# A change to a kernel

A Trainium2 kernel in raw Bass. Each change is traced through the code before it is run; then its result is given, and at the end why.

## The inputs

From the reference program:

~~~python
kernel_name = 'mk_adj_resnorm_d2_adj_256_b71803'
_drawn_inputs = setup_inputs
def setup_inputs(seed: int = 0):
    np.random.seed(seed)
    _w = jnp.asarray
    def _rec_inputs():
        import jax
        import jax.numpy as jnp
        _gk = jax.random.key(seed)
        x = -0.000929 + 1 * jax.random.normal(jax.random.fold_in(_gk, 1), (8192, 256), jnp.float32)
        _a = jax.random.bernoulli(jax.random.fold_in(_gk, 2), 0.00195312, (8192, 8192))
        _a = jnp.logical_or(_a, jnp.swapaxes(_a, -1, -2))
        _a = jnp.logical_or(_a, jnp.eye(8192, dtype=bool))
        _af = _a.astype(jnp.float32)
        _af = _af * jax.random.uniform(jax.random.fold_in(_gk, 3), (8192, 8192), jnp.float32, 0.05, 5.41998)
        adj = _af
        return x, adj
    x, adj = _rec_inputs()
    def _L0_gnn_setup():
        import jax, jax.numpy as jnp
        import numpy as np
        N = 4096
        IN_DIM = 256
        H = 4
        D = 64
        NEG_SLOPE = 0.2
        key = jax.random.key(seed)
        k_h, k_adj, k_zero, k_W, k_a = jax.random.split(key, 5)
        h = jax.random.normal(k_h, (N, IN_DIM), dtype=jnp.float32)
        adj = jax.random.normal(k_adj, (N, N), dtype=jnp.float32)
        keep = jax.random.uniform(k_zero, (N, N)) >= 0.3
        adj_bias = jnp.where(keep, adj, 0.0)
        W = jax.random.normal(k_W, (IN_DIM, H * D), dtype=jnp.float32) * 0.05
        a = jax.random.normal(k_a, (H, 2 * D), dtype=jnp.float32) * 0.05
        return {'h': h, 'adj_bias': adj_bias, 'W': W, 'a': a}
    _L0_gnn_all = _L0_gnn_setup()
    _L0_gnn_in = {k: v for k, v in _L0_gnn_all.items() if k in ('W', 'a', )}
    del _L0_gnn_all
    def _L1_gnn_setup():
        import jax, jax.numpy as jnp
        import numpy as np
        N = 8192
        D = 256
        DENSITY = 0.02
        key = jax.random.key(seed)
        k1, k2, k3, k4 = jax.random.split(key, 4)
        inputs = jax.random.normal(k1, (N, D), dtype=jnp.float32)
        vals = jax.random.uniform(k2, (N, N), dtype=jnp.float32, minval=0.1, maxval=1.0)
        mask = jax.random.uniform(k3, (N, N), dtype=jnp.float32) < DENSITY
        adj = jnp.where(mask, vals, 0.0)
        H_v = 0.1 * jax.random.normal(k4, (D, 1), dtype=jnp.float32)
        return {'inputs': inputs, 'adj': adj, 'H_v': H_v}
    _L1_gnn_all = _L1_gnn_setup()
    _L1_gnn_in = {k: v for k, v in _L1_gnn_all.items() if k in ('H_v', )}
    del _L1_gnn_all
    return {
        "x": x,
        "adj": adj,
        "L0_gnn_W": _L0_gnn_in["W"],
        "L0_gnn_a": _L0_gnn_in["a"],
        "L1_gnn_H_v": _L1_gnn_in["H_v"],
    }
def setup_inputs(seed=0):
    import zlib
    import numpy as np
    out = dict(_drawn_inputs(seed))
    spreads = {}
    factors = {}
    for name, (base, spread) in spreads.items():
        noise = np.random.default_rng([zlib.crc32(name.encode()), seed]).standard_normal(out[name].shape)
        drawn = base * np.exp(spread * noise) if base else spread * noise
        out[name] = jnp.asarray(drawn.astype(out[name].dtype))
    for name, factor in factors.items():
        out[name] = (out[name] * factor).astype(out[name].dtype)
    return out
~~~

## The kernel

This version passes the check below. Parts that the changes do not touch are left out, as marked.

~~~python
import numpy as np
import concourse.bass as bass
from concourse import mybir
from contextlib import ExitStack
F32 = mybir.dt.float32
I32 = mybir.dt.int32
ALU = mybir.AluOpType
ACT = mybir.ActivationFunctionType
AX = mybir.AxisListType
P = 128
N = 8192
D = 256
H = 4
DH = D // H
T = N // P
HC = DH + 1
KC = D // P
EPS = 1e-5
SLOPE = 0.2
HIDDEN = -3.0e38
SEEN = -1.0e38
class Shared:
    def __init__(self, nc, ctx):
        def sb(name, shape, dt=F32):
            return ctx.enter_context(nc.sbuf_tensor(name, shape, dt))
        self.ident = sb("ident", [P, P])
        self.neg_half = sb("neg_half", [P, 1])
        self.wx = sb("wx", [P, KC, D + 2 * H])
        self.hv = sb("hv", [P, D])
        self.E = sb("E", [P, T, 2 * H])
        self.S = sb("S", [P, T])
# ... lines 32 to 37 stand in the diff
            return ctx.enter_context(nc.semaphore(name))
        ab = ctx.enter_context(nc.sbuf_tensor("ab", [P, KC, 2 * H], F32))
        wt = ctx.enter_context(nc.sbuf_tensor("wt", [P, KC, D], F32))
        ps_t = ctx.enter_context(nc.psum_tensor("ps_wt", [P, KC, D], F32))
        ps_a = ctx.enter_context(nc.psum_tensor("ps_wa", [P, KC, 2 * H], F32))
        ab_zero, ident_zero, ident_made = sem("ab_zero"), sem("ident_zero"), sem("ident_made")
        w_loaded, a_loaded, hv_loaded = sem("w_loaded"), sem("a_loaded"), sem("hv_loaded")
        wt_made, wt_copied, wa_made, wa_copied = sem("wt_made"), sem("wt_copied"), sem("wa_made"), sem("wa_copied")
        block = ctx.enter_context(nc.Block())
        @block.sync
        def _(sp):
            for c in range(KC):
                sp.dma_start(sh.wx[:, c, 0:D], W[c * P:(c + 1) * P, :]).then_inc(w_loaded, 16)
            sp.dma_start(sh.hv[:, :], hv.rearrange("d o -> o d").to_broadcast([P, D])).then_inc(hv_loaded, 16)
            sp.wait_ge(ab_zero, 1)
            for h in range(H):
                c, p0 = h * DH // P, h * DH % P
                for side in range(2):
                    sp.dma_start(ab[p0:p0 + DH, c, side * H + h:side * H + h + 1],
                                 a[h:h + 1, side * DH:(side + 1) * DH].rearrange("o d -> d o")).then_inc(a_loaded, 16)
            sp.wait_ge(a_loaded, 16 * 2 * H)
# ... lines 59 to 61 left out
        def _(pool):
            pool.memset(ab[:, :, :], 0.0).then_inc(ab_zero, 1)
            pool.memset(sh.neg_half[:, :], -0.5)
            pool.memset(sh.ident[:, :], 0.0).then_inc(ident_zero, 1)
            pool.wait_ge(ident_zero, 1)
            pool.affine_select(out=sh.ident[:, :], in_=sh.ident[:, :], compare_op=ALU.not_equal, fill=1.0,
                               base=0, pattern=[[-1, P]], channel_multiplier=1).then_inc(ident_made, 1)
        @block.tensor
        def _(pe):
            pe.wait_ge(ident_made, 1)
            pe.wait_ge(w_loaded, 16 * KC)
            for c in range(KC):
                for b in range(KC):
                    last = pe.transpose(ps_t[:, b, c * P:(c + 1) * P], sh.wx[:, c, b * P:(b + 1) * P], sh.ident[:, :])
            last.then_inc(wt_made, 1)
            pe.wait_ge(wt_copied, 1)
            pe.wait_ge(a_loaded, 16 * 2 * H)
            for c in range(KC):
                for b in range(KC):
                    last = pe.matmul(ps_a[:, c, :], wt[:, b, c * P:(c + 1) * P], ab[:, b, :],
                                     start=(b == 0), stop=(b == KC - 1))
            last.then_inc(wa_made, 1)
        @block.vector
        def _(dve):
            dve.wait_ge(wt_made, 1)
            dve.tensor_copy(wt[:, :, :], ps_t[:, :, :]).then_inc(wt_copied, 1)
# ... lines 88 to 103 stand in the diff
        block = ctx.enter_context(nc.Block())
        @block.sync
        def _(sp):
            with sp.Fori(0, T // U) as u:
                for k in range(2):
                    sp.wait_ge(x_used, u * 2 + (k + 1))
                    sp.dma_start(X[:, k, :, :],
                                 x[bass.ds((u * U + k * XB) * P, XB * P), :].rearrange("(t p) d -> p t d", p=P)
                                 ).then_inc(x_loaded[k], 16)
            for k in range(2):
                sp.wait_ge(x_loaded[k], 16 * T // U)
        @block.tensor
        def _(pe):
            pe.sem_inc(x_used, 2)
            def transpose_x(u, b):
                if b % XB == 0:
                    pe.wait_ge(x_loaded[b // XB], u * 16 + 16)
                pe.wait_ge(xt_copied, u * U + (b + 1))
                for c in range(KC):
                    last = pe.transpose(ps_x[b % 2][:, c * P:(c + 1) * P],
# ... lines 124 to 127 left out
            with pe.Fori(0, T // U) as u:
                transpose_x(u, 0)
                for b in range(U):
# ... lines 131 to 134 left out
                    for c in range(KC):
                        last = pe.matmul(ps_w[b % 2][:, :], xt[:, b % 2, c * P:(c + 1) * P], sh.wx[:, c, :],
# ... lines 137 to 139 left out
        def _(dve):
            dve.sem_inc(xt_copied, 2)
            with dve.Fori(0, T // U) as u:
                for b in range(U):
                    dve.wait_ge(xt_made, u * U + (b + 1))
                    dve.tensor_copy(xt[:, b % 2, :], ps_x[b % 2][:, :]).then_inc(xt_copied, 1)
        @block.scalar
        def _(act):
# ... lines 148 to 155 left out
GB = 4
NG = T // GB
def attend_pe(pe, sh, z, pt, ps_t, acc, n, rhs, z_made, zt_made, pt_copied, pt_used, acc_free, acc_made):
    def transpose_group(g):
        pe.wait_ge(pt_copied, n * NG + (g + 1))
        for b in range(GB):
            j = g * GB + b
            last = pe.transpose(ps_t[g % 2][:, b * P:(b + 1) * P], z[:, j * P:(j + 1) * P], sh.ident[:, :])
# ... lines 164 to 195 left out
def general_layer0(nc, sh, V, x, adj):
    with ExitStack() as ctx:
        def sem(name):
            return ctx.enter_context(nc.semaphore(name))
        def sb(name, shape, dt=F32):
            return ctx.enter_context(nc.sbuf_tensor(name, shape, dt))
        A = sb("g0_adj", [P, N])
        z = sb("g0_z", [P, N])
        eb = sb("g0_eb", [P, N])
        xin, agg, ex, y, out1 = (sb(f"g0_{s}", [P, D]) for s in ("x", "agg", "ex", "y", "out"))
        pt = sb("g0_pt", [P, 2, GB * P])
        neg_max, m, own, r = (sb(f"g0_{s}", [P, 1]) for s in ("nm", "m", "own", "r"))
        st, mv, s1 = sb("g0_st", [P, 6]), sb("g0_mv", [P, 2]), sb("g0_s1", [P, 1])
        ps_t = [ctx.enter_context(nc.psum_tensor(f"g0_pst{i}", [P, GB * P], F32)) for i in range(2)]
        acc = ctx.enter_context(nc.psum_tensor("g0_acc", [P, HC], F32))
        e_stored, e_ready = sem("e_stored"), sem("e_ready")
        adj_loaded, x_loaded, eb_loaded = sem("g0_adj_loaded"), sem("g0_x_loaded"), sem("g0_eb_loaded")
        tile_done, eb_used = sem("g0_tile_done"), sem("g0_eb_used")
        z_ready, z_made, zt_made, pt_copied = sem("g0_z_ready"), sem("g0_z_made"), sem("g0_zt_made"), sem("g0_pt_copied")
        pt_used, acc_free, acc_made = sem("g0_pt_used"), sem("g0_acc_free"), sem("g0_acc_made")
        low_made, ex_made, var_made, rstd_made = sem("g0_low"), sem("g0_ex"), sem("g0_var"), sem("g0_rstd")
        x1_made, x1_stored, s_made, s_stored = sem("g0_x1_made"), sem("g0_x1_stored"), sem("g0_s_made"), sem("g0_s_stored")
        block = ctx.enter_context(nc.Block())
# ... lines 219 to 287 left out
        def _(pool):
            with pool.Fori(0, T) as t:
                rstd_pool(pool, sh, mv, var_made, rstd_made, t + 1)
        @block.scalar
        def _(act):
            act.sem_inc(pt_copied, 2)
            with act.Fori(0, T) as t:
                for h in range(H):
                    attend_act(act, z, neg_max, pt, ps_t, t * H + h, z_ready, z_made, zt_made, pt_copied, pt_used)
                act.wait_ge(low_made, t + 1)
                act.activation(ex[:, :], ex[:, :], ACT.Exp).then_inc(ex_made, 1)
        @block.tensor
        def _(pe):
            pe.sem_inc(pt_used, 2)
            with pe.Fori(0, T) as t:
                for h in range(H):
                    attend_pe(pe, sh, z, pt, ps_t, acc[:, :], t * H + h, lambda j: V[:, j, h, :],
                              z_made, zt_made, pt_copied, pt_used, acc_free, acc_made)
def general_layer1(nc, sh, adj, out):
    CH = 2048
    with ExitStack() as ctx:
        def sem(name):
            return ctx.enter_context(nc.semaphore(name))
        def sb(name, shape, dt=F32):
            return ctx.enter_context(nc.sbuf_tensor(name, shape, dt))
        X1 = sb("g1_x1", [P, T, D + 1])
        A = sb("g1_adj", [P, N])
        z = sb("g1_z", [P, N])
        sbc = sb("g1_s", [P, N])
        hide = sb("g1_hide", [P, CH])
        y, out1 = sb("g1_y", [P, D]), sb("g1_out", [P, D])
        pt = sb("g1_pt", [P, 2, GB * P])
        neg_max, m, seen, r = (sb(f"g1_{s}", [P, 1]) for s in ("nm", "m", "seen", "r"))
        st, mv = sb("g1_st", [P, 6]), sb("g1_mv", [P, 2])
        ps_t = [ctx.enter_context(nc.psum_tensor(f"g1_pst{i}", [P, GB * P], F32)) for i in range(2)]
        acc = ctx.enter_context(nc.psum_tensor("g1_acc", [P, D + 1], F32))
        x1_loaded, s_loaded, adj_loaded, adj_used = sem("g1_x1"), sem("g1_s_loaded"), sem("g1_adj_loaded"), sem("g1_adj_used")
        ones_made = sem("g1_ones")
        z_ready, z_made, zt_made, pt_copied = sem("g1_z_ready"), sem("g1_z_made"), sem("g1_zt_made"), sem("g1_pt_copied")
        pt_used, acc_free, acc_made = sem("g1_pt_used"), sem("g1_acc_free"), sem("g1_acc_made")
        var_made, rstd_made, y_made, y_stored = sem("g1_var"), sem("g1_rstd"), sem("g1_y_made"), sem("g1_y_stored")
        block = ctx.enter_context(nc.Block())
        @block.sync
        def _(sp):
# ... lines 332 to 340 left out
        def _(dve):
# ... lines 342 to 369 left out
        def _(pool):
            pool.memset(X1[:, :, D:D + 1], 1.0).then_inc(ones_made, 1)
            with pool.Fori(0, T) as t:
                rstd_pool(pool, sh, mv, var_made, rstd_made, t + 1)
        @block.scalar
        def _(act):
            act.sem_inc(pt_copied, 2)
            with act.Fori(0, T) as t:
                attend_act(act, z, neg_max, pt, ps_t, t, z_ready, z_made, zt_made, pt_copied, pt_used)
        @block.tensor
        def _(pe):
            pe.sem_inc(pt_used, 2)
            pe.wait_ge(ones_made, 1)
            pe.wait_ge(x1_loaded, 16)
            with pe.Fori(0, T) as t:
                attend_pe(pe, sh, z, pt, ps_t, acc[:, :], t, lambda j: X1[:, j, :],
                          z_made, zt_made, pt_copied, pt_used, acc_free, acc_made)
def general(nc, sh, x, adj, out):
    with nc.sbuf_tensor("V_general", [P, T, H, HC], F32) as V:
        with nc.semaphore("ones_in_v") as ones_in_v, nc.Block() as block:
            @block.gpsimd
# ... lines 391 to 404 stand in the diff
    import numpy as _np
    import concourse.bacc as _bacc
    from concourse import mybir as _mybir
    from concourse.bass_utils import run_bass_kernel_spmd as _run
    nc = _bacc.Bacc("TRN2", target_bir_lowering=False, num_devices=1)
    arrays, args = {}, []
    for name in _INS:
        a = _np.ascontiguousarray(inputs[name])
        arrays[f"in_{name}_dram"] = a
        args.append(nc.dram_tensor(f"in_{name}_dram", a.shape, _mybir.dt.from_np(a.dtype), kind="ExternalInput").ap())
    for i, (shape, dtype) in enumerate(_OUTS):
        dt = _mybir.dt.from_np(_np.dtype(dtype))
# ... lines 417 to 420 left out
~~~

## The check

Each version is built for the chip and then run in the instruction-level simulator with its race detector on. The run must end, and the outputs must be finite and agree with the reference within bounds. A version can fail by a data race, a semaphore race, a deadlock, NaN or inf, wrong values, a read of memory that it has not written, or a refusal by the build. The simulator fills memory that was never written with NaN and refuses most reads of bytes that still belong to an earlier tile. The race detector takes semaphore waits and drains, with what follows from them, as order. Queue order serves between TensorE's matmuls and transposes, except in the row-tile case below; on another engine it does not order a compute instruction's write after an earlier compute instruction's read, whatever the distance. It also counts as data races, when nothing orders them, two engines on one PSUM bank and 32-partition quadrant, reads included; two matmuls from different row tiles of one tiling mode into one bank and quadrant; and two Pool instructions in which different Q7 cores both read or both write the same 16 partitions, the cores being counted from each operand's start partition. A wait on an engine's compute instruction covers its earlier compute instructions. Most reads of SBUF or PSUM bytes last written under another tensor's name are refused, padding included.

## Change 1, to the kernel above

~~~diff
--- before.py
+++ after.py
@@ -32,6 +32,7 @@
         self.x1_dram = nc.dram_tensor("x1_dram", [N, D], F32, kind="Internal").ap()
         self.s_dram = nc.dram_tensor("s_dram", [1, N], F32, kind="Internal").ap()
         self.e_dram = nc.dram_tensor("e_dram", [H, N], F32, kind="Internal").ap()
+        self.a_dram = nc.dram_tensor("a_dram", [H, N], F32, kind="Internal").ap()
 def setup(nc, sh, W, a, hv):
     with ExitStack() as ctx:
         def sem(name):
@@ -88,16 +89,16 @@
             dve.wait_ge(wa_made, 1)
             dve.tensor_copy(sh.wx[:, :, D:D + 2 * H], ps_a[:, :, :]).then_inc(wa_copied, 1)
             dve.wait_ge(wa_copied, 1)
-def project(nc, sh, V, x):
+def project(nc, sh, V, x, path):
     U = 8
     XB = 4
     with ExitStack() as ctx:
         def sem(name):
-            return ctx.enter_context(nc.semaphore(name))
-        X = ctx.enter_context(nc.sbuf_tensor("x_in", [P, 2, XB, D], F32))
-        xt = ctx.enter_context(nc.sbuf_tensor("xt", [P, 2, D], F32))
-        ps_x = [ctx.enter_context(nc.psum_tensor(f"ps_x{i}", [P, D], F32)) for i in range(2)]
-        ps_w = [ctx.enter_context(nc.psum_tensor(f"ps_w{i}", [P, D + 2 * H], F32)) for i in range(2)]
+            return ctx.enter_context(nc.semaphore(path + name))
+        X = ctx.enter_context(nc.sbuf_tensor(path + "x_in", [P, 2, XB, D], F32))
+        xt = ctx.enter_context(nc.sbuf_tensor(path + "xt", [P, 2, D], F32))
+        ps_x = [ctx.enter_context(nc.psum_tensor(f"{path}ps_x{i}", [P, D], F32)) for i in range(2)]
+        ps_w = [ctx.enter_context(nc.psum_tensor(f"{path}ps_w{i}", [P, D + 2 * H], F32)) for i in range(2)]
         x_loaded = [sem(f"x_loaded{k}") for k in range(2)]
         x_used, xt_made = sem("x_used"), sem("xt_made")
         xt_copied, wh_made, wh_copied = sem("xt_copied"), sem("wh_made"), sem("wh_copied")
@@ -391,14 +392,670 @@
             def _(pool):
                 pool.memset(V[:, :, :, DH:HC], 1.0).then_inc(ones_in_v, 1)
                 pool.wait_ge(ones_in_v, 1)
-        project(nc, sh, V, x)
+        project(nc, sh, V, x, "g_")
         general_layer0(nc, sh, V, x, adj)
     general_layer1(nc, sh, adj, out)
+SUP = 512
+NS = N // SUP
+IT = SUP // P
+CG = 8
+NGR = T // CG
+RING = 4
+MXQ = 1024
+NMX = IT * (N // MXQ)
+LIMIT = 1.0e15
+A_LIMIT = 1.0e30
+def need(eng, sem, value):
+    if not isinstance(value, int) or value > 0:
+        eng.wait_ge(sem, value)
+def gate(eng, sem, value, passed):
+    if not isinstance(value, int):
+        eng.wait_ge(sem, value)
+        eng.sem_inc(passed, 1)
+    else:
+        need(eng, sem, value)
+def factors(nc, sh, F, V):
+    with ExitStack() as ctx:
+        def sem(name):
+            return ctx.enter_context(nc.semaphore(name))
+        part_max = ctx.enter_context(nc.sbuf_tensor("f_part_max", [P, H], F32))
+        emax = ctx.enter_context(nc.sbuf_tensor("f_emax", [P, H], F32))
+        rows = ctx.enter_context(nc.sbuf_tensor("f_rows", [T, H, P], F32))
+        ps = ctx.enter_context(nc.psum_tensor("f_ps", [T, H, P], F32))
+        part_made, emax_made, shifted, exp_made = sem("f_part"), sem("f_emax_made"), sem("f_shift"), sem("f_exp")
+        rows_made, rows_copied, rows_stored, v_scaled = sem("f_rows_made"), sem("f_rows_copied"), sem("f_rows_stored"), sem("f_v")
+        block = ctx.enter_context(nc.Block())
+        @block.vector
+        def _(dve):
+            dve.tensor_reduce(part_max[:, :], sh.E[:, :, H:2 * H].rearrange("p t h -> p h t"), AX.X, ALU.max).then_inc(part_made, 1)
+            dve.wait_ge(emax_made, 1)
+            over = emax[:, :].unsqueeze(1).to_broadcast([P, T, H])
+            dve.tensor_tensor(out=F.t[:, :, :], in0=sh.E[:, :, H:2 * H], in1=over, op=ALU.subtract)
+            dve.tensor_tensor(out=F.a[:, :, :], in0=sh.E[:, :, 0:H], in1=over, op=ALU.add).then_inc(shifted, 1)
+            dve.wait_ge(exp_made, 1)
+            for t0 in range(0, T, 8):
+                dve.tensor_tensor(out=V[:, t0:t0 + 8, :, :].rearrange("p t h d -> p (t h) d"),
+                                  in0=V[:, t0:t0 + 8, :, :].rearrange("p t h d -> p (t h) d"),
+                                  in1=F.z[:, t0:t0 + 8, :].rearrange("p t h -> p (t h)").unsqueeze(2).to_broadcast([P, 8 * H, DH]),
+                                  op=ALU.mult).then_inc(v_scaled, 1)
+            dve.wait_ge(rows_made, 1)
+            dve.tensor_copy(rows[:, :, :], ps[:, :, :]).then_inc(rows_copied, 1)
+        @block.gpsimd
+        def _(pool):
+            pool.wait_ge(part_made, 1)
+            pool.partition_all_reduce(emax[:, :], part_max[:, :], P, bass.bass_isa.ReduceOp.max).then_inc(emax_made, 1)
+        @block.scalar
+        def _(act):
+            act.wait_ge(shifted, 1)
+            act.activation(F.z[:, :, :], F.t[:, :, :], ACT.Exp, scale=SLOPE).then_inc(exp_made, 1)
+            act.activation(F.t[:, :, :], F.t[:, :, :], ACT.Exp, scale=1.0 - SLOPE).then_inc(exp_made, 1)
+            act.activation(F.a[:, :, :], F.a[:, :, :], ACT.Exp, scale=1.0 - SLOPE).then_inc(exp_made, 1)
+        @block.tensor
+        def _(pe):
+            pe.wait_ge(exp_made, 3)
+            for h in range(H):
+                last = pe.transpose(ps[:, h, :], F.a[:, :, h], sh.ident[:, :])
+            last.then_inc(rows_made, 1)
+        @block.sync
+        def _(sp):
+            sp.wait_ge(rows_copied, 1)
+            sp.dma_start(sh.a_dram.rearrange("h (t p) -> t h p", p=P), rows[:, :, :]).then_inc(rows_stored, 16)
+            sp.wait_ge(rows_stored, 16)
+class Factors:
+    def __init__(self, nc, ctx):
+        self.a, self.t, self.z, self.r = (
+            ctx.enter_context(nc.sbuf_tensor(f"fac_{s}", [P, T, H], F32)) for s in "atzr")
+def fast_layer0(nc, sh, F, V, x, adj):
+    with ExitStack() as ctx:
+        def sem(name):
+            return ctx.enter_context(nc.semaphore("l0_" + name))
+        def sb(name, shape, dt=F32):
+            return ctx.enter_context(nc.sbuf_tensor("l0_" + name, shape, dt))
+        G = sb("G", [P, RING, IT, CG * P])
+        hide = sb("hide", [P, 2, CG * P])
+        mx_in = sb("mx_in", [P, MXQ])
+        ab = sb("ab", [P, H, SUP])
+        W = sb("W", [P, RING, H, SUP])
+        mx_part, mx4 = sb("mx_part", [P, NMX]), sb("mx4", [P, IT])
+        nm_next, nm = sb("nm_next", [P, IT]), sb("nm", [P, IT])
+        oT, dT = sb("oT", [P, 2, SUP]), sb("dT", [P, SUP])
+        r4, mv = sb("r4", [P, 2, H]), sb("mv", [P, 2, 4])
+        xin, agg, ex = (sb(s, [P, 2, D]) for s in ("xin", "agg", "ex"))
+        y = sb("y", [P, 2, D])
+        junk, st, s1, eps = sb("junk", [P, D]), sb("st", [P, 6]), sb("s1", [P, 1]), sb("eps", [P, 1])
+        gT = [ctx.enter_context(nc.psum_tensor(f"l0_gT{i}", [P, SUP], F32)) for i in range(RING)]
+        acc = [ctx.enter_context(nc.psum_tensor(f"l0_acc{i}", [P, SUP], F32)) for i in range(2)]
+        den = ctx.enter_context(nc.psum_tensor("l0_den", [P, SUP], F32))
+        back = ctx.enter_context(nc.psum_tensor("l0_back", [P, D + P], F32))
+        adj_loaded = [sem(f"adj_loaded{i}") for i in range(RING)]
+        hide_made, hidden, g_made = sem("hide_made"), sem("hidden"), sem("g_made")
+        gt_made, at_act, at_pool, w_made, mm_done = sem("gt_made"), sem("at_act"), sem("at_pool"), sem("w_made"), sem("mm_done")
+        mx_loaded, mx_read, nm_made, nm_taken = sem("mx_loaded"), sem("mx_read"), sem("nm_made"), sem("nm_taken")
+        ab_loaded, sums_copied, pool_passed = sem("ab_loaded"), sem("sums_copied"), sem("pool_passed")
+        back_made, agg_made, low_made, ex_made = sem("back_made"), sem("agg_made"), sem("low_made"), sem("ex_made")
+        y_made, mv_made, rstd_made, x1_made, s_made = sem("y_made"), sem("mv_made"), sem("rstd_made"), sem("x1_made"), sem("s_made")
+        xin_loaded = [sem(f"xin_loaded{i}") for i in range(2)]
+        x1_stored = [sem(f"x1_stored{i}") for i in range(2)]
+        eps_made, sp_passed = sem("eps_made"), sem("sp_passed")
+        block = ctx.enter_context(nc.Block())
+        def max_slot(c):
+            return c // 3 * 2 + c % 3 - 1 if c % 3 and c // 3 * 2 < NMX else None
+        def when(c, start):
+            return (c - start) // 8 if c >= start and (c - start) % 8 == 0 and (c - start) // 8 < IT else None
+        @block.sync
+        def _(sp):
+            def load_group(s, g):
+                gate(sp, gt_made, s * T + CG * (g - RING + 1), sp_passed)
+                row, col = (s + g // NGR) * SUP, (g % NGR) * CG * P
+                sp.dma_start(G[:, g % RING, :, :],
+                             adj[bass.ds(row, SUP), col:col + CG * P].rearrange("(t p) j -> p t j", p=P)
+                             ).then_inc(adj_loaded[g % RING], 16)
+            def load_max(s, m):
+                gate(sp, mx_read, s * NMX + m, sp_passed)
+                it, q = m // (N // MXQ), m % (N // MXQ)
+                sp.dma_start(mx_in[:, :], adj[bass.ds(s * SUP + it * P, P), q * MXQ:(q + 1) * MXQ]).then_inc(mx_loaded, 16)
+            def load_ab(s):
+                gate(sp, at_act, s * T, sp_passed)
+                gate(sp, at_pool, s * T, sp_passed)
+                sp.dma_start(ab[:, :, :], sh.a_dram[:, bass.ds(s * SUP, SUP)].unsqueeze(0).to_broadcast([P, H, SUP])
+                             ).then_inc(ab_loaded, 16)
+            def load_x(s, it):
+                gate(sp, low_made, s * IT + it + 1, sp_passed)
+                sp.dma_start(xin[:, it % 2, :], x[bass.ds(s * SUP + it * P, P), :]).then_inc(xin_loaded[it % 2], 16)
+            def store_x1(s, it):
+                gate(sp, x1_made, s * IT + it + 3, sp_passed)
+                sp.dma_start(sh.x1_dram[bass.ds(s * SUP + it * P, P), :], y[:, it % 2, :]).then_inc(x1_stored[it % 2], 16)
+            def body(s, first, last):
+                for c in range(T):
+                    if c % CG == 0 and not (last and c // CG + 3 >= NGR):
+                        load_group(s, c // CG + 3)
+                    if max_slot(c) is not None and not last:
+                        load_max(s + 1, max_slot(c))
+                    if when(c, 1) is not None and not first:
+                        load_x(s - 1, when(c, 1))
+                    if when(c, 32) is not None and not first:
+                        store_x1(s - 1, when(c, 32))
+                if not last:
+                    load_ab(s + 1)
+            for i in range(2):
+                sp.sem_inc(x1_stored[i], 16)
+            load_group(0, 0)
+            for m in range(NMX):
+                load_max(0, m)
+            load_group(0, 1)
+            load_group(0, 2)
+            load_ab(0)
+            body(0, True, False)
+            with sp.Fori(1, NS - 1) as s:
+                body(s, False, False)
+            body(NS - 1, False, True)
+            for it in range(IT):
+                load_x(NS - 1, it)
+                if it >= 1:
+                    store_x1(NS - 1, it - 1)
+            store_x1(NS - 1, IT - 1)
+            for i in range(2):
+                sp.wait_ge(x1_stored[i], 16 * T // 2 + 16)
+        @block.vector
+        def _(dve):
+            def weigh(s, c):
+                need(dve, at_act, s * T + (c + 1))
+                need(dve, at_pool, s * T + (c + 1))
+                need(dve, gt_made, s * T + (c + 1))
+                w = W[:, c % RING, :, :]
+                dve.scalar_tensor_tensor(out=w, in0=w, scalar=1.0,
+                                         in1=gT[c % RING][:, :].unsqueeze(1).to_broadcast([P, H, SUP]),
+                                         op0=ALU.max, op1=ALU.mult).then_inc(w_made, 1)
+            def hide_zeros(s, g, it):
+                n = s * (NGR * IT) + (g * IT + it)
+                need(dve, adj_loaded[g % RING], s * 32 + 16 * (g // RING + 1))
+                need(dve, hidden, n - 1)
+                dve.tensor_scalar(hide[:, it % 2, :], G[:, g % RING, it, :], 0.0, HIDDEN,
+                                  ALU.is_equal, ALU.mult).then_inc(hide_made, 1)
+            def row_max(s, m):
+                need(dve, mx_loaded, s * (NMX * 16) + 16 * (m + 1))
+                dve.reduce_max(mx_part[:, m:m + 1], mx_in[:, :], AX.X).then_inc(mx_read, 1)
+            def finish_max(s):
+                dve.drain()
+                dve.tensor_reduce(mx4[:, :], mx_part[:, :].rearrange("p (t q) -> p t q", t=IT), AX.X, ALU.max)
+                dve.drain()
+                need(dve, nm_taken, s)
+                dve.tensor_scalar(nm_next[:, :], mx4[:, :], 0.0, -1.0, ALU.max, ALU.mult).then_inc(nm_made, 1)
+            def normalise(s, it):
+                e = s * IT + it
+                need(dve, back_made, e + 2)
+                need(dve, low_made, e + 1)
+                dve.reciprocal(r4[:, it % 2, :], back[:, D:D + P:P // H])
+                dve.drain()
+                dve.tensor_tensor(out=agg[:, it % 2, :].rearrange("p (h d) -> p h d", h=H),
+                                  in0=back[:, 0:D].rearrange("p (h d) -> p h d", h=H),
+                                  in1=r4[:, it % 2, :].unsqueeze(2).to_broadcast([P, H, DH]), op=ALU.mult).then_inc(agg_made, 1)
+            def stats(s, it):
+                e = s * IT + it
+                need(dve, x1_made, e + 1)
+                need(dve, y_made, e + 1)
+                dve.bn_stats(st[:, :], y[:, it % 2, :])
+                dve.drain()
+                dve.bn_aggr(mv[:, it % 2, 0:2], st[:, :]).then_inc(mv_made, 1)
+            def score(s, it):
+                need(dve, x1_made, s * IT + it + 3)
+                dve.tensor_tensor_reduce(out=junk[:, :], in0=y[:, it % 2, :], in1=sh.hv[:, :], scale=1.0, scalar=0.0,
+                                         op0=ALU.mult, op1=ALU.add, accum_out=s1[:, 0:1])
+                dve.drain()
+                dve.tensor_copy(sh.S[:, bass.ds(s * IT + it, 1)], s1[:, :]).then_inc(s_made, 1)
+            def body(s, first, last):
+                for c in range(T):
+                    weigh(s, c)
+                    g = c // CG + 2
+                    if 3 <= c % CG < 3 + IT and not (last and g >= NGR):
+                        hide_zeros(s, g, c % CG - 3)
+                    if max_slot(c) is not None and not last:
+                        row_max(s + 1, max_slot(c))
+                    if c == 50 and not last:
+                        finish_max(s + 1)
+                    if not first:
+                        for start, step in ((7, normalise), (17, stats), (24, score)):
+                            if when(c, start) is not None:
+                                step(s - 1, when(c, start))
+            dve.sem_inc(agg_made, 1)
+            dve.sem_inc(s_made, 2)
+            for m in range(NMX):
+                row_max(0, m)
+                if m == 3:
+                    for it in range(2):
+                        hide_zeros(0, 0, it)
+            finish_max(0)
+            for it in range(2, IT):
+                hide_zeros(0, 0, it)
+            for it in range(IT):
+                hide_zeros(0, 1, it)
+            body(0, True, False)
+            with dve.Fori(1, NS - 1) as s:
+                body(s, False, False)
+            body(NS - 1, False, True)
+            for it in range(IT):
+                normalise(NS - 1, it)
+                stats(NS - 1, it)
+                score(NS - 1, it)
+        @block.gpsimd
+        def _(pool):
+            def outer(s, c):
+                if c == 0:
+                    need(pool, ab_loaded, s * 16 + 16)
+                gate(pool, mm_done, s * T + (c - RING + 1), pool_passed)
+                pool.tensor_scalar(W[:, c % RING, H - 1, :], ab[:, H - 1, :], F.t[:, c, H - 1:H], 0.0,
+                                   ALU.mult, ALU.add).then_inc(at_pool, 1)
+            def hide_add(s, g, it):
+                n = s * (NGR * IT) + (g * IT + it)
+                need(pool, hide_made, n + 1)
+                pool.tensor_tensor(out=G[:, g % RING, it, :], in0=G[:, g % RING, it, :], in1=hide[:, it % 2, :],
+                                   op=ALU.add).then_inc(hidden, 1)
+            def elu_parts(s, it):
+                e, b = s * IT + it, it % 2
+                need(pool, x1_stored[b], s * 32 + 16 * (it // 2 + 1))
+                need(pool, s_made, e + 1)
+                need(pool, xin_loaded[b], s * 32 + 16 * (it // 2 + 1))
+                gate(pool, agg_made, e + 2, pool_passed)
+                pool.tensor_copy(F.r[:, bass.ds(e, 1), :].squeeze(1), r4[:, b, :])
+                pool.tensor_scalar(ex[:, b, :], agg[:, b, :], 0.0, -3.0e38, ALU.min, ALU.max)
+                pool.tensor_scalar(agg[:, b, :], agg[:, b, :], 3.0e38, 0.0, ALU.min, ALU.max)
+                pool.drain()
+                pool.tensor_tensor(out=y[:, b, :], in0=agg[:, b, :], in1=xin[:, b, :], op=ALU.add).then_inc(low_made, 1)
+            def residual(s, it):
+                b = it % 2
+                gate(pool, ex_made, s * IT + it + 1, pool_passed)
+                pool.tensor_scalar(ex[:, b, :], ex[:, b, :], -1.0, 1.0, ALU.add, ALU.mult)
+                pool.drain()
+                pool.tensor_tensor(out=y[:, b, :], in0=y[:, b, :], in1=ex[:, b, :], op=ALU.add).then_inc(y_made, 1)
+            def rstd(s, it):
+                b = it % 2
+                need(pool, mv_made, s * IT + it + 1)
+                pool.tensor_tensor(out=mv[:, b, 1:2], in0=mv[:, b, 1:2], in1=eps[:, :], op=ALU.add)
+                pool.drain()
+                pool.tensor_tensor(out=mv[:, b, 2:3], in0=mv[:, b, 1:2], in1=sh.neg_half[:, :], op=ALU.pow)
+                pool.drain()
+                pool.tensor_tensor(out=mv[:, b, 3:4], in0=mv[:, b, 0:1], in1=mv[:, b, 2:3], op=ALU.mult)
+                pool.drain()
+                pool.tensor_scalar(mv[:, b, 3:4], mv[:, b, 3:4], -1.0, 0.0, ALU.mult, ALU.add).then_inc(rstd_made, 1)
+            def body(s, first, last):
+                for c in range(T):
+                    outer(s, c)
+                    g = c // CG + 1
+                    if c % CG < IT and not (last and g >= NGR):
+                        hide_add(s, g, c % CG)
+                    if not first:
+                        for start, step in ((13, elu_parts), (19, residual), (23, rstd)):
+                            if when(c, start) is not None:
+                                step(s - 1, when(c, start))
+            pool.sem_inc(low_made, 2)
+            pool.memset(eps[:, :], EPS).then_inc(eps_made, 1)
+            for it in range(IT):
+                hide_add(0, 0, it)
+            body(0, True, False)
+            with pool.Fori(1, NS - 1) as s:
+                body(s, False, False)
+            body(NS - 1, False, True)
+            for it in range(IT):
+                elu_parts(NS - 1, it)
+                residual(NS - 1, it)
+                rstd(NS - 1, it)
+        @block.scalar
+        def _(act):
+            def outer(s, c):
+                if c == 0:
+                    need(act, ab_loaded, s * 16 + 16)
+                need(act, mm_done, s * T + (c - RING + 1))
+                for h in range(H - 1):
+                    last = act.activation(W[:, c % RING, h, :], ab[:, h, :], ACT.Copy, scale=F.t[:, c, h:h + 1])
+                last.then_inc(at_act, 1)
+            def exponentiate(s, g, it):
+                n = s * (NGR * IT) + (g * IT + it)
+                need(act, hidden, n + 1)
+                act.activation(G[:, g % RING, it, :], G[:, g % RING, it, :], ACT.Exp, bias=nm[:, it:it + 1], scale=1.0
+                               ).then_inc(g_made, 1)
+            def take_max(s):
+                need(act, g_made, s * (NGR * IT))
+                need(act, nm_made, s + 1)
+                act.activation(nm[:, :], nm_next[:, :], ACT.Copy).then_inc(nm_taken, 1)
+                act.drain()
+            def copy_sums(s):
+                need(act, mm_done, s * T + T)
+                need(act, back_made, s * IT + 1)
+                for q in range(2):
+                    act.activation(oT[:, q, :], acc[q][:, :], ACT.Copy)
+                act.activation(dT[:, :], den[:, :], ACT.Copy).then_inc(sums_copied, 1)
+            def elu_exp(s, it):
+                need(act, low_made, s * IT + it + 3)
+                act.activation(ex[:, it % 2, :], ex[:, it % 2, :], ACT.Exp).then_inc(ex_made, 1)
+            def norm(s, it):
+                b = it % 2
+                need(act, rstd_made, s * IT + it + 1)
+                act.activation(y[:, b, :], y[:, b, :], ACT.Identity, bias=mv[:, b, 3:4], scale=mv[:, b, 2:3]
+                               ).then_inc(x1_made, 1)
+            def body(s, first, last):
+                for c in range(T):
+                    if c == RING - 1 and not first:
+                        copy_sums(s - 1)
+                    outer(s, c)
+                    g = c // CG + 1
+                    if c == T - 7 and not last:
+                        take_max(s + 1)
+                    if 2 <= c % CG < 2 + IT and not (last and g >= NGR):
+                        exponentiate(s, g, c % CG - 2)
+                    if not first:
+                        for start, step in ((15, elu_exp), (25, norm)):
+                            if when(c, start) is not None:
+                                step(s - 1, when(c, start))
+            act.sem_inc(x1_made, 2)
+            take_max(0)
+            for it in range(IT):
+                exponentiate(0, 0, it)
+            body(0, True, False)
+            with act.Fori(1, NS - 1) as s:
+                body(s, False, False)
+            body(NS - 1, False, True)
+            copy_sums(NS - 1)
+            for it in range(IT):
+                elu_exp(NS - 1, it)
+                norm(NS - 1, it)
+        @block.tensor
+        def _(pe):
+            def turn(s, c):
+                if c % CG == 0:
+                    need(pe, g_made, s * (NGR * IT) + (c // CG + 1) * IT)
+                need(pe, w_made, s * T + (c - RING + 1))
+                for it in range(IT):
+                    last = pe.transpose(gT[c % RING][:, it * P:(it + 1) * P],
+                                        G[:, c // CG % RING, it, (c % CG) * P:(c % CG + 1) * P], sh.ident[:, :])
+                last.then_inc(gt_made, 1)
+            def turn_ahead(s, c, last):
+                if c < T:
+                    turn(s, c)
+                elif not last:
+                    turn(s + 1, c - T)
+            def product(s, c):
+                if c == 0:
+                    need(pe, sums_copied, s)
+                need(pe, w_made, s * T + (c + 1))
+                for h in range(H):
+                    half = slice(h % 2 * DH, h % 2 * DH + DH)
+                    pe.matmul(acc[h // 2][half, :], V[:, c, h, :], W[:, c % RING, h, :], start=(c == 0), stop=(c == T - 1))
+                for h in range(H):
+                    last = pe.matmul(den[h * 32:(h + 1) * 32, :], F.z[:, c, h:h + 1].to_broadcast([P, 32]),
+                                     W[:, c % RING, h, :], start=(c == 0), stop=(c == T - 1))
+                last.then_inc(mm_done, 1)
+            def turn_back(s, it):
+                e = s * IT + it
+                if it == 0:
+                    need(pe, sums_copied, s + 1)
+                need(pe, agg_made, e + 1)
+                for q in range(2):
+                    pe.transpose(back[:, q * P:(q + 1) * P], oT[:, q, it * P:(it + 1) * P], sh.ident[:, :])
+                pe.transpose(back[:, D:D + P], dT[:, it * P:(it + 1) * P], sh.ident[:, :]).then_inc(back_made, 1)
+            def body(s, first, last):
+                for c in range(T):
+                    turn_ahead(s, c + 2, last)
+                    if when(c, 4) is not None and not first:
+                        turn_back(s - 1, when(c, 4))
+                    product(s, c)
+            pe.sem_inc(back_made, 1)
+            turn(0, 0)
+            turn(0, 1)
+            body(0, True, False)
+            with pe.Fori(1, NS - 1) as s:
+                body(s, False, False)
+            body(NS - 1, False, True)
+            for it in range(IT):
+                turn_back(NS - 1, it)
+def score_rows(nc, sh, F, ok):
+    with ExitStack() as ctx:
+        def sem(name):
+            return ctx.enter_context(nc.semaphore(name))
+        row = ctx.enter_context(nc.sbuf_tensor("sr_row", [T, P], F32))
+        fine = ctx.enter_context(nc.sbuf_tensor("sr_fine", [P, 2, T * H], F32))
+        ps = ctx.enter_context(nc.psum_tensor("sr_ps", [T, P], F32))
+        turned, copied, stored = sem("sr_turned"), sem("sr_copied"), sem("sr_stored")
+        block = ctx.enter_context(nc.Block())
+        @block.tensor
+        def _(pe):
+            pe.transpose(ps[:, :], sh.S[:, :], sh.ident[:, :]).then_inc(turned, 1)
+        @block.vector
+        def _(dve):
+            dve.wait_ge(turned, 1)
+            dve.tensor_copy(row[:, :], ps[:, :]).then_inc(copied, 1)
+            a, r = F.a[:, :, :].rearrange("p t h -> p (t h)"), F.r[:, :, :].rearrange("p t h -> p (t h)")
+            dve.scalar_tensor_tensor(out=fine[:, 0, :], in0=a, scalar=1.0, in1=r, op0=ALU.max, op1=ALU.mult)
+            dve.tensor_scalar(fine[:, 1, :], a, A_LIMIT, None, ALU.is_le)
+            dve.drain()
+            dve.tensor_scalar(fine[:, 0, :], fine[:, 0, :], LIMIT, None, ALU.is_le)
+            dve.drain()
+            dve.tensor_tensor(out=fine[:, 0, :], in0=fine[:, 0, :], in1=fine[:, 1, :], op=ALU.mult)
+            dve.drain()
+            dve.tensor_reduce(ok[:, 0:1], fine[:, 0, :], AX.X, ALU.min)
+        @block.sync
+        def _(sp):
+            sp.wait_ge(copied, 1)
+            sp.dma_start(sh.s_dram[0, :].rearrange("(t p) -> t p", p=P), row[:, :]).then_inc(stored, 16)
+            sp.wait_ge(stored, 16)
+def fast_layer1(nc, sh, R1, adj, out):
+    Q = 4
+    QW = N // Q
+    QG = NG // Q
+    with ExitStack() as ctx:
+        def sem(name):
+            return ctx.enter_context(nc.semaphore("l1_" + name))
+        def sb(name, shape, dt=F32):
+            return ctx.enter_context(nc.sbuf_tensor("l1_" + name, shape, dt))
+        X1 = sb("x1", [P, T, D])
+        sbc = sb("sbc", [P, N])
+        A = sb("A", [P, 2, N])
+        hide = sb("hide", [P, 2, QW])
+        pt = sb("pt", [P, RING, GB * P])
+        mq, nm, d4 = sb("mq", [P, Q]), sb("nm", [P, 2, 1]), sb("d4", [P, 2, Q])
+        y, out1 = sb("y", [P, 2, D]), sb("out", [P, 2, D])
+        st, mv, r, eps = sb("st", [P, 6]), sb("mv", [P, 2, 4]), sb("r", [P, 1]), sb("eps", [P, 1])
+        pT = [ctx.enter_context(nc.psum_tensor(f"l1_pT{i}", [P, GB * P], F32)) for i in range(RING)]
+        acc = [ctx.enter_context(nc.psum_tensor(f"l1_acc{i}", [P, D], F32)) for i in range(2)]
+        x1_loaded, s_loaded, eps_made, sp_passed = sem("x1_loaded"), sem("s_loaded"), sem("eps_made"), sem("sp_passed")
+        adj_loaded = [[sem(f"adj_loaded{b}{q}") for q in range(Q)] for b in range(2)]
+        hide_made, z_made, hidden, nm_made, p_made = sem("hide_made"), sem("z_made"), sem("hidden"), sem("nm_made"), sem("p_made")
+        pT_made, pt_copied, mm_done, acc_read = sem("pT_made"), sem("pt_copied"), sem("mm_done"), sem("acc_read")
+        mv_made, rstd_made, y_made = sem("mv_made"), sem("rstd_made"), sem("y_made")
+        stored = [sem(f"stored{b}") for b in range(2)]
+        block = ctx.enter_context(nc.Block())
+        def pairs(eng, body):
+            for b in range(2):
+                body(b, b, False)
+            with eng.Fori(1, T // 2 - 1) as u:
+                for b in range(2):
+                    body(u * 2 + b, b, False)
+            for b in range(2):
+                body(T - 2 + b, b, b == 1)
+        @block.sync
+        def _(sp):
+            def load(t, b):
+                for q in range(Q):
+                    gate(sp, pT_made, (t - 2) * NG + QG * (q + 1), sp_passed)
+                    sp.dma_start(A[:, b, q * QW:(q + 1) * QW], adj[bass.ds(t * P, P), q * QW:(q + 1) * QW]
+                                 ).then_inc(adj_loaded[b][q], 16)
+            def store(t, b):
+                gate(sp, y_made, t + 1, sp_passed)
+                sp.dma_start(out[bass.ds(t * P, P), :], out1[:, b, :]).then_inc(stored[b], 16)
+            for b in range(2):
+                sp.sem_inc(stored[b], 16)
+            sp.dma_start(sbc[:, :], sh.s_dram[0:1, :].to_broadcast([P, N])).then_inc(s_loaded, 16)
+            load(0, 0)
+            sp.dma_start(X1[:, :, :], sh.x1_dram.rearrange("(t p) d -> p t d", p=P)).then_inc(x1_loaded, 16)
+            load(1, 1)
+            load(2, 0)
+            with sp.Fori(0, T // 2 - 2) as u:
+                for b in range(2):
+                    store(u * 2 + b, b)
+                    load(u * 2 + (b + 3), 1 - b)
+            store(T - 4, 0)
+            load(T - 1, 1)
+            for t in range(T - 3, T):
+                store(t, t % 2)
+            for b in range(2):
+                sp.wait_ge(stored[b], 16 * T // 2 + 16)
+        @block.vector
+        def _(dve):
+            def logits(t, b, last):
+                for q in range(Q):
+                    part = A[:, b, q * QW:(q + 1) * QW]
+                    n = t * Q + q
+                    need(dve, adj_loaded[b][q], (t - b) * 8 + 16)
+                    need(dve, hidden, n - 1)
+                    dve.tensor_scalar(hide[:, q % 2, :], part, 0.0, HIDDEN, ALU.is_equal, ALU.mult).then_inc(hide_made, 1)
+                    dve.tensor_tensor_reduce(out=part, in0=part, in1=sbc[:, q * QW:(q + 1) * QW], scale=1.0, scalar=0.0,
+                                             op0=ALU.mult, op1=ALU.max, accum_out=mq[:, q:q + 1]).then_inc(z_made, 1)
+                dve.drain()
+                need(dve, p_made, (t - 1) * Q)
+                dve.tensor_reduce(nm[:, b, :], mq[:, :], AX.X, ALU.max, negate=True).then_inc(nm_made, 1)
+            def finish(t, b):
+                need(dve, mm_done, t * NG + NG)
+                dve.tensor_reduce(r[:, :], d4[:, b, :], AX.X, ALU.add)
+                dve.drain()
+                dve.reciprocal(r[:, :], r[:, :])
+                dve.drain()
+                dve.tensor_copy(R1[:, bass.ds(t, 1)], r[:, :])
+                need(dve, y_made, t - 1)
+                dve.scalar_tensor_tensor(out=y[:, b, :], in0=acc[b][:, :], scalar=r[:, 0:1],
+                                         in1=X1[:, bass.ds(t, 1), :].squeeze(1), op0=ALU.mult, op1=ALU.add).then_inc(acc_read, 1)
+                dve.drain()
+                dve.bn_stats(st[:, :], y[:, b, :])
+                dve.drain()
+                dve.bn_aggr(mv[:, b, 0:2], st[:, :]).then_inc(mv_made, 1)
+            def body(t, b, last):
+                if not last:
+                    logits(t + 1, 1 - b, last)
+                finish(t, b)
+            dve.wait_ge(s_loaded, 16)
+            logits(0, 0, False)
+            dve.wait_ge(x1_loaded, 16)
+            pairs(dve, body)
+        @block.gpsimd
+        def _(pool):
+            def hide_add(t, b):
+                for q in range(Q):
+                    part = A[:, b, q * QW:(q + 1) * QW]
+                    need(pool, z_made, t * Q + (q + 1))
+                    pool.tensor_tensor(out=part, in0=part, in1=hide[:, q % 2, :], op=ALU.add).then_inc(hidden, 1)
+            def rstd(t, b):
+                need(pool, mv_made, t + 1)
+                pool.tensor_tensor(out=mv[:, b, 1:2], in0=mv[:, b, 1:2], in1=eps[:, :], op=ALU.add)
+                pool.drain()
+                pool.tensor_tensor(out=mv[:, b, 2:3], in0=mv[:, b, 1:2], in1=sh.neg_half[:, :], op=ALU.pow)
+                pool.drain()
+                pool.tensor_tensor(out=mv[:, b, 3:4], in0=mv[:, b, 0:1], in1=mv[:, b, 2:3], op=ALU.mult)
+                pool.drain()
+                pool.tensor_scalar(mv[:, b, 3:4], mv[:, b, 3:4], -1.0, 0.0, ALU.mult, ALU.add).then_inc(rstd_made, 1)
+            def body(t, b, last):
+                if not last:
+                    hide_add(t + 1, 1 - b)
+                rstd(t, b)
+            pool.memset(eps[:, :], EPS).then_inc(eps_made, 1)
+            hide_add(0, 0)
+            pairs(pool, body)
+        @block.scalar
+        def _(act):
+            def probabilities(t, b, q):
+                n = t * Q + q
+                part = A[:, b, q * QW:(q + 1) * QW]
+                if q == 0:
+                    need(act, nm_made, t + 1)
+                    need(act, acc_read, t - 1)
+                need(act, hidden, n + 1)
+                act.activation(part, part, ACT.Exp, bias=nm[:, b, :], scale=1.0, accum_out=d4[:, b, q:q + 1]).then_inc(p_made, 1)
+            def norm(t, b):
+                need(act, stored[b], (t - b) * 8 + 16)
+                need(act, rstd_made, t + 1)
+                act.activation(out1[:, b, :], y[:, b, :], ACT.Identity, bias=mv[:, b, 3:4], scale=mv[:, b, 2:3]).then_inc(y_made, 1)
+            def body(t, b, last):
+                for g in range(NG):
+                    need(act, pT_made, t * NG + (g + 1))
+                    need(act, mm_done, t * NG + (g - RING + 1))
+                    act.activation(pt[:, g % RING, :], pT[g % RING][:, :], ACT.Copy).then_inc(pt_copied, 1)
+                    if g == 5 and not (isinstance(t, int) and t == 0):
+                        norm(t - 1, 1 - b)
+                    if g >= 8 and g % 2 == 0 and not last:
+                        probabilities(t + 1, 1 - b, (g - 8) // 2)
+                if last:
+                    norm(t, b)
+            for q in range(Q):
+                probabilities(0, 0, q)
+            pairs(act, body)
+        @block.tensor
+        def _(pe):
+            def turn(t, b, g):
+                if g % QG == 0:
+                    need(pe, p_made, t * Q + (g // QG + 1))
+                need(pe, pt_copied, t * NG + (g - RING + 1))
+                for k in range(GB):
+                    j = g * GB + k
+                    last = pe.transpose(pT[g % RING][:, k * P:(k + 1) * P], A[:, b, j * P:(j + 1) * P], sh.ident[:, :])
+                last.then_inc(pT_made, 1)
+            def body(t, b, last):
+                for g in range(NG):
+                    if g + 2 < NG:
+                        turn(t, b, g + 2)
+                    elif not last:
+                        turn(t + 1, 1 - b, g + 2 - NG)
+                    need(pe, pt_copied, t * NG + (g + 1))
+                    if g == 0:
+                        need(pe, acc_read, t - 1)
+                    for k in range(GB):
+                        j = g * GB + k
+                        mm = pe.matmul(acc[b][:, :], pt[:, g % RING, k * P:(k + 1) * P], X1[:, j, :],
+                                       start=(j == 0), stop=(j == T - 1))
+                    mm.then_inc(mm_done, 1)
+            pe.wait_ge(x1_loaded, 16)
+            turn(0, 0, 0)
+            turn(0, 0, 1)
+            pairs(pe, body)
+def verdict(nc, ok, R1, bad):
+    with ExitStack() as ctx:
+        def sem(name):
+            return ctx.enter_context(nc.semaphore(name))
+        fine = ctx.enter_context(nc.sbuf_tensor("v_fine", [P, T], F32))
+        both = ctx.enter_context(nc.sbuf_tensor("v_both", [P, 2], F32))
+        per_part, reduced = sem("v_part"), sem("v_reduced")
+        block = ctx.enter_context(nc.Block())
+        @block.vector
+        def _(dve):
+            dve.tensor_scalar(fine[:, :], R1[:, :], LIMIT, None, ALU.is_le)
+            dve.drain()
+            dve.tensor_reduce(both[:, 0:1], fine[:, :], AX.X, ALU.min)
+            dve.drain()
+            dve.tensor_tensor(out=both[:, 0:1], in0=both[:, 0:1], in1=ok[:, 0:1], op=ALU.mult)
+            dve.drain()
+            dve.tensor_scalar(both[:, 0:1], both[:, 0:1], -1.0, 1.0, ALU.mult, ALU.add).then_inc(per_part, 1)
+            dve.wait_ge(reduced, 1)
+            dve.tensor_copy(bad[:, 0:1], both[:, 1:2])
+        @block.gpsimd
+        def _(pool):
+            pool.wait_ge(per_part, 1)
+            pool.partition_all_reduce(both[:, 1:2], both[:, 0:1], P, bass.bass_isa.ReduceOp.max).then_inc(reduced, 1)
 def program(nc, x, adj, W, a, hv, out):
     with ExitStack() as ctx:
         sh = Shared(nc, ctx)
+        ok = ctx.enter_context(nc.sbuf_tensor("ok", [P, 1], F32))
+        R1 = ctx.enter_context(nc.sbuf_tensor("R1", [P, T], F32))
+        bad = ctx.enter_context(nc.sbuf_tensor("bad", [P, 1], I32))
         setup(nc, sh, W, a, hv)
-        general(nc, sh, x, adj, out)
+        with ExitStack() as layer0:
+            F = Factors(nc, layer0)
+            with nc.sbuf_tensor("V", [P, T, H, DH], F32) as V:
+                project(nc, sh, V, x, "f_")
+                factors(nc, sh, F, V)
+                fast_layer0(nc, sh, F, V, x, adj)
+            score_rows(nc, sh, F, ok)
+        fast_layer1(nc, sh, R1, adj, out)
+        verdict(nc, ok, R1, bad)
+        failed = nc.values_load(bad[0:1, 0:1], min_val=0, max_val=1)
+        with nc.If(failed > 0):
+            general(nc, sh, x, adj, out)
+        nc.end_all_ifs()
 _INS = ['x', 'adj', 'L0_gnn_W', 'L0_gnn_a', 'L1_gnn_H_v']
 _OUTS = [((N, D), 'float32')]
 def kernel(**inputs):
~~~

### Trace

1. Hunks in diff order.
   - `Shared` gains `a_dram` [4, 8192].
   - `project` takes `path`, which prefixes its SBUF, PSUM and semaphore names.
   - `general` calls `project(..., "g_")`.
   - New constants and the helpers `need` and `gate` appear.
   - `factors` touches F.a, F.t, F.z, V, `f_ps`, and semaphores f_shift, f_exp and others.
   - `fast_layer0` adds G, W, hide, ab and eight PSUM tensors.
   - `score_rows`, `fast_layer1` (A, hide, mq, four pT, two acc) and `verdict` are new.
   - `program` runs the fast path, loads `bad`, and runs `general` under an If.

2. Names. Does `project`, now traced twice, collide? The prefixes "f_" and "g_" separate `x_in`, `xt`, `ps_x`, `ps_w` and the semaphores. "f_x_in" does not meet `f_part_max` or `f_rows`. "g_xt" differs from the "g0_" and "g1_" names. No clash is visible.

3. SBUF in `fast_layer0`, bytes per partition.
   - Shared: ident 512, neg_half 4, wx 2112, hv 1024, E 2048, S 256, in all 5956. ok, R1 and bad add 264. Factors is 4*1024 = 4096. V is 65536.
   - Local: G 65536, hide 8192, mx_in 4096, ab 8192, W 32768, making 118784. mx_part, mx4 and both nm add 176. oT and dT add 6144. r4 and mv add 64. xin, agg and ex add 6144. y 2048, junk 1024, st, s1 and eps 32. Local sum 134416.
   - Total 210268, against about 212,800 (about 208 KiB: 224 KiB less the 16 KiB scratch). About 2,500 bytes remain, more than rounding of some twenty small tensors takes.

4. SBUF in `fast_layer1`: X1 65536, sbc 32768, A 65536, hide 16384, pt 8192, y and out 4096, in all 192512 plus about 6.4 KB of shared and small tensors. F and V are closed by then. It fits.

5. PSUM. Layer 0 has four gT (2 KiB each), two acc, den, and back at 384*4 = 1536 bytes, which is eight banks. Layer 1 has four pT and two acc. `f_ps` is 4*128*4 = 2048 bytes, one bank. The matmuls of heads 0 and 1 into `acc[0]` use partitions 0-63 and 64-127, and `den` uses one quadrant per head. The Trainium skill's PSUM page puts the zero region at bank times written quadrants, so each `start=(c == 0)` clears only its own head's bits.

6. Layer 0 ring, PE against DVE. `turn(s, c)` waits w_made >= s*64+c-3. For c=4 that is 1, so weigh(0) has read gT[0]. `outer` waits mm_done >= c-3, so W[0] is rewritten only after product 0. `weigh` waits at_act, at_pool and gt_made at c+1. Start: turn 0 and 1, body turns 2, product 0 needs w_made 1, which needs outer(0,0) and ab_loaded. SP issues `load_ab(0)` after group 2 with no wait on later work except mx_read, which DVE supplies once adj chunks land. DVE's two early `hide_zeros(0,0,·)` need only group 0. No cycle is seen here.

7. G ring. load_group(s,g) waits gt_made >= s*64+8(g-3). For g=4 that is 8, meaning chunks 0..7 of slot 0 are turned. The adj_loaded target is s*32+16*(g//4+1), and for g=4 it is 32, matching two loads. One load per slot is in flight. These close.

8. Layer 0 epilogue buffers. low_made starts at 2, so low_made >= e+1 means items through e-2 are done. That guards xin, agg and r4, since Pool's `F.r` copy precedes the incrementing add. x1_made also starts at 2, so `stats` waiting e+1 covers ACT's read of mv for e-2. `store_x1` waits e+3, its own item. y is freed by x1_stored and s_made, both waited in `elu_parts`. These cross-engine reuses close.

9. Inside `factors`, the scalar block needs its own look:
   `act.activation(F.z..., F.t..., ACT.Exp, scale=SLOPE).then_inc(exp_made, 1)`
   `act.activation(F.t..., F.t..., ACT.Exp, scale=1.0 - SLOPE).then_inc(exp_made, 1)`.
   The first instruction reads all 256 elements of F.t in each partition. The second writes the same 256. Is anything between them? There is no drain and no ACT wait on exp_made; the only ACT wait is `wait_ge(shifted, 1)`, ahead of both. The stated check says queue order on an engine other than TensorE does not order a write after an earlier read, whatever the distance. The read of F.t by the first and the write by the second are therefore unordered: a data race, on every schedule.

10. Could the DVE wait `dve.wait_ge(exp_made, 1)` supply order? It holds DVE only, and nothing passes from DVE back to ACT before the second activation. The race is not closed.

11. The same shape recurs in `elu_parts`: `pool.tensor_scalar(ex[...], agg[...], ...)` reads agg, and the next line writes agg in place. The drain comes only after both. This is a second unordered write after read, on Pool, with the same partitions on the same cores.

12. In `logits`, DVE's `tensor_scalar(hide..., part, ...)` reads part. Then `tensor_tensor_reduce(out=part, ...)` writes it with no drain or wait between. Also `tensor_reduce(nm[:, b, :], mq...)` of logits(0) reads mq, and logits(1) writes mq[:, 0:1] after waits on adj_loaded, hidden >= 3 and x1_loaded, none of which follows that reduce. Both are the same kind.

13. Remaining layer 1 reuses: nm[b] waits p_made (t-1)*4, d4[b] waits acc_read t-1, and mv[b] waits y_made t-1, each reaching item t-2. Each A quarter's reload waits pT_made, which counts the turns of that quarter. `store` and `load` alternate without a cycle on the first trip: store(0) needs norm(0), which runs in ACT body t=1 at g=5, and tile 1 is already loaded.

14. `verdict` writes `bad` as the last DVE instruction, with the end of Block before `values_load`. How much order that end gives is builder behaviour not printed, so nothing rests on it. `ok` is written in `score_rows` and read after many DVE drains.

15. Ranking. The F.t race in `factors` is met first, before any layer runs, and does not depend on timing; agg, part and mq follow. Values would probably be right, since the later instruction trails the earlier one elementwise, so the detector is what stops the run. The forecast is a data race. The residual doubt is whether the detector flags such near-lockstep pairs in practice.

Verdict before the run: it fails with a data race (chance of passing: 23 in 100).

### Result

The version deadlocked.

~~~text
DeadlockException: Deadlock detected!
simulate(): machine quiescent with 42 timeline(s) still parked — deadlock:
  core 0 I-2054: parked on SemWait { wait: SyncWait { sync_type: semaphore, id: 130, ant_name: Some("l0_hidden"), wait_mode: sem_ge_reg, wait_value: None, wait_reg: Some("DVE_tmp_2051") }, receive_overhead_ns: 7 }
  core 0 I-3381: parked on SemWait { wait: SyncWait { sync_type: semaphore, id: 155, ant_name: Some("l0_x1_stored0"), wait_mode: sem_ge_reg, wait_value: None, wait_reg: Some("Pool_tmp_3377") }, receive_overhead_ns: 8 }
  core 0 I-4669: parked on SemWait { wait: SyncWait { sync_type: semaphore, id: 146, ant_name: Some("l0_low_made"), wait_mode: sem_ge_reg, wait_value: None, wait_reg: Some("Activation_tmp_4666") }, receive_overhead_ns: 8 }
  core 0 I-6760: parked on SemWait { wait: SyncWait { sync_type: semaphore, id: 135, ant_name: Some("l0_w_made"), wait_mode: sem_ge_reg, wait_value: None, wait_reg: Some("PE_tmp_6757") }, receive_overhead_ns: 29 }
[cut]
~~~

## Trying a fix

No step of the trace closes this ring. The DVE line waits on l0_hidden, Pool on l0_x1_stored0, Activation on l0_low_made and PE on l0_w_made; the message is cut before any SP line. At c=29, `elu_parts(s-1, 2)` waits for item 0's store. SP reaches `store_x1` only at c=32. At c=31 it must issue `load_max` slot 20, which needs `row_max` slot 19 at DVE's c=29. There `hide_zeros`, with g=5 and it=2, comes first and needs 21 of this slab's `hidden` increments; Pool has made 20 and makes the next at c=32. The added `when(c, 32)` sets this off, and the same order recurs at Pool's c=37. The store must precede that `load_max`, yet follow `norm` at c=25. Start 28 puts every item's store there and keeps the buffer guards.

~~~diff
--- before.py
+++ after.py
@@ -534,6 +534,6 @@
                     if when(c, 1) is not None and not first:
                         load_x(s - 1, when(c, 1))
-                    if when(c, 32) is not None and not first:
-                        store_x1(s - 1, when(c, 32))
+                    if when(c, 28) is not None and not first:
+                        store_x1(s - 1, when(c, 28))
                 if not last:
                     load_ab(s + 1)
~~~

Stores now sit at SP's c=28, 36, 44 and 52, after norms at 25, 33, 41 and 49. Before the first, SP needs only 18 of the slab's max reads, which DVE has made by c=26, so Pool can pass c=29. Store counts and space are unchanged. The main risk is a fault that the deadlock hid: the F.t, agg, part and mq reuses of steps 9, 11 and 12 may be reported as races. That keeps the chance moderate. Chance of passing: 66 in 100.

The patched version failed with a data race.

~~~text
RaceCondition: Single-core race (core 0)
WRITE(l1_mq) without proper synchronization with prior op READ(l1_mq) which is DVE instruction #2625, but this WRITE is only synchronized with DVE instructions through #2624.
Prior Instruction I-8473 : DVE TensorReduce out=[dt.float32@l1_nm_set:[[2, 128], [1, 1]]] in=[dt.float32@l1_mq_set:[[4, 128], [1, 4]]] op=AluOpType.max axis=AxisListType.X negate=True  update:S[l1_nm_made]++1
Current Instruction I-8478 : DVE TENSOR_TENSOR_REDUCE_MULT_MAX out=[dt.float32@l1_A_set+8192:[[16384, 128], [1, 2048]], dt.float32@l1_mq_set:[[4, 128], [1, 1]]] in=[dt.float32@l1_A_set+8192:[[16384, 128], [1, 2048]], dt.float32@l1_sbc_set:[[8192, 128], [1, 2048]], 0, 1] isa_opcode=174 verify=True op_name=TENSOR_TENSOR_REDUCE_MULT_MAX rd1_en=True subdim=0 shape=CustomDveShape.TTSS imm2=0.0 row=2 perf_max=0 stateful=False 
~~~

### A second try, on top of the first

The deadlock is gone and the run now reaches layer 1, so the first cause held; a fault it hid shows. Step 12 already named it: prior I-8473 is the DVE reduce of `logits(0)` reading `l1_mq`, and I-8478 is the q=1 or later-numbered instruction's kind, a `TENSOR_TENSOR_REDUCE` writing one `l1_mq` column. Its output at `l1_A_set+8192`, with a row of 16384, is the start of buffer b=1, hence q=0 of `logits(1)`. Order reaches #2624 and the read is #2625, just after the drain in `logits(0)`. Later calls of `logits` have the drains of `finish` between them; only the first two stand back to back. A drain must therefore stand between `logits(0, 0, False)` and `pairs(dve, body)`. Placed there, it leaves the steady loop alone.

~~~diff
--- before.py
+++ after.py
@@ -933,4 +933,5 @@
             dve.wait_ge(s_loaded, 16)
             logits(0, 0, False)
+            dve.drain()
             dve.wait_ge(x1_loaded, 16)
             pairs(dve, body)
~~~

The drain completes the `nm` reduce of tile 0 before tile 1 writes `mq`, and DVE waits for no other engine in it, so it adds no ring, count or space. Reuses of `r`, `st` and `mq` in later tiles have drains from `finish`. The F.t, agg and part pairs ran earlier without a report, which favours passing. What remains is an unseen fault later in layer 1, in `verdict` or in the values. Chance of passing: 84 in 100.

The patched version passed the check.

The pass confirms both patches: the second run had cleared the ring with start 28, and the drain then closed the `l1_mq` race. They cure both faults, though the patched version was not run on a chip.

The F.t, agg and part pairs stand unmended; no run reported them.

- "must precede that `load_max`, yet follow `norm`": the `x1_made` gate orders the store after `norm` at any index, and a later `elu_parts` could also open the ring.
- "is the q=1 or later-numbered instruction's kind": it is q=0 of tile 1.
- "A drain must therefore stand between": a DVE wait for `nm_made` to reach 1 there, or a drain in `logits` after its `nm` reduce, would order it too.

## Why change 1 failed

Each engine passes its waits in program order, so a supplier's earlier gates count as part of the wait; the code shows this. Before the change `fast_layer0` and this interleaving did not exist. A chip would hang too: the Trainium skill's page on debugging hangs lists unsatisfiable semaphore waits as a cause.

The second fault rests on the check's stated rule: outside TensorE, queue order does not order a write after an earlier read.

The trace in hindsight. Step 8 failed. It checked that `need(pool, x1_stored[b], s * 32 + 16 * (it // 2 + 1))` protects y, but never asked whether the store could be issued before Pool blocked. Tabulating `when` for `elu_parts` and for `store_x1`, and then reading the SP and DVE lines between them, shows the cycle. Step 6 ran the ring at the start only, without the epilogue or a middle trip.

Step 9 called the F.t race certain on every schedule, step 10 held it unclosed, and step 15 ranked it first. Step 11 and the first half of step 12 foretold races on agg and part in the same way. The first run ended in a deadlock, and the patched version passed with the F.t, agg and part pairs unchanged. So the detector reported none of them, although the stated queue rule reads as step 9 applied it; the runs do not show why.

Step 12 was right about mq, which was reported once the deadlock no longer hid it.

To carry over. When epilogue steps are interleaved into a pipelined loop on several in-order engines, tabulate the trip index of each wait and of the instruction that satisfies it. Then follow every earlier gate on the supplier's queue in a steady trip, not only at the start. For buffers reused on one engine, also check the first trips, where the instructions that separate later uses may not have come yet.
